# A change to a kernel

A Trainium2 kernel in raw Bass. Each change is traced through the code before it is run; then its result is given, and at the end why.

## The inputs

From the reference program:

~~~python
kernel_name = 'mk_audio_tower_d2_tok_audfeat256_r4_5ba2db'
~~~

The reference program's inputs, by name, type and shape:

~~~text
x: float32 [16, 4, 750]
L0_tok_W1: float32 [64, 4]
L0_tok_b1: float32 [64]
L0_tok_W2: float32 [64, 64]
L0_tok_b2: float32 [64]
L0_tok_W3: float32 [64, 4]
L0_tok_b3: float32 [64]
L0_tok_W4: float32 [64, 64]
L0_tok_b4: float32 [64]
L0_attn_Wq: float32 [64, 64]
L0_attn_Wk: float32 [64, 64]
L0_attn_Wv: float32 [64, 64]
L0_ffn_hl_w: float32 [4, 16, 64]
L0_ffn_hl_b: float32 [4, 16]
L0_ffn_wq: float32 [4, 4, 16, 16]
L0_ffn_wk: float32 [4, 16, 16]
L0_ffn_wv: float32 [4, 16, 16]
L0_ffn_gate_w: float32 [4, 4, 64]
L0_ffn_gate_b: float32 [4, 4]
L0_ffn_ln_g: float32 [16]
L0_ffn_ln_b: float32 [16]
L0_ffn_fc1_w: float32 [16, 16]
L0_ffn_fc1_b: float32 [16]
L0_ffn_fc2_w: float32 [16, 16]
L0_ffn_fc2_b: float32 [16]
L0_ffn_fnorm_g: float32 [16]
L0_ffn_fnorm_b: float32 [16]
L0_ffn_fgate_w: float32 [4, 64]
L1_attn_Wk: float32 [64, 64]
L1_attn_Wq: float32 [64, 64]
L1_attn_Wv: float32 [64, 64]
L1_attn_Wlr: float32 [64, 1]
L1_attn_blr: float32 [1]
L1_attn_Ws: float32 [2, 64, 64]
L1_attn_bs: float32 [2, 64]
L1_ffn_Wq_pk: float32 [64, 512]
L1_ffn_pk_keys: float32 [2, 64, 8, 32]
L1_ffn_Wq: float32 [64, 512]
L1_ffn_keys_table: float32 [32768, 64]
L1_ffn_values_table: float32 [32768, 64]
L1_ffn_Wo: float32 [512, 64]
~~~

## The kernel

This version passes the check below. Parts that the changes do not touch are left out, as marked.

~~~python
import concourse.bass as bass
from concourse import mybir
from contextlib import ExitStack
FP = mybir.dt.float32
BF = mybir.dt.bfloat16
U32 = mybir.dt.uint32
ALU = mybir.AluOpType
ACT = mybir.ActivationFunctionType
AXX = mybir.AxisListType.X
B, CH, L, D = 16, 4, 750, 64
TP, NT = 125, 6
HALF = L // 2
STEPS = 8
NH, NE, HD = 4, 4, 16
# ... lines 15 to 20 left out
def wait_apart(eng, semaphore, value):
    eng.wait_ge(semaphore, value)
    eng.sem_inc(PASSED[eng.engine], 1)
# ... lines 24 to 29 left out
def layernorm(nc, dve, k, src, dst, groups, width, eps, wait_rstd, done, scale=None, shift=None):
# ... lines 31 to 43 left out
    nc.vector.tensor_scalar(var, var, 1.0 / width, eps, ALU.mult, ALU.add).then_inc(k.var_ready, 1)
    wait_rstd()
    if scale is None:
        nc.vector.tensor_tensor(dst, dev, bcast(rstd, width), ALU.mult).then_inc(done, 1)
    else:
# ... lines 49 to 52 left out
        nc.vector.tensor_tensor(dst, dev, shift[0:TP, :].unsqueeze(1).to_broadcast([TP, groups, width]), ALU.add)\
            .then_inc(done, 1)
# ... lines 55 to 59 left out
class Attention:
    def __init__(self, nc, k, sem, name, units):
        self.nc, self.k, self.units = nc, k, units
        self.n = len(units)
        self.nb_second = [sum(u.nb > 3 for u in units[:m]) for m in range(len(units) + 1)]
        self.scores_ready = sem(name + "_scores_ready")
        self.max_ready = sem(name + "_max_ready")
        self.probs_ready = sem(name + "_probs_ready")
        self.first_turned = sem(name + "_first_turned")
        self.second_turned = sem(name + "_second_turned")
        self.first_copied = sem(name + "_first_copied")
        self.second_copied = sem(name + "_second_copied")
        self.out_ready = sem(name + "_out_ready")
    def tensor(self, pe, it, m):
# ... lines 74 to 89 left out
        if 1 <= m <= N:
# ... lines 91 to 99 left out
            if u.nb > 3:
                if n >= 1:
                    pe.wait_ge(self.second_copied, it * self.nb_second[N] + self.nb_second[n])
                for b in range(3, u.nb):
                    last = nc.tensor.transpose(k.T[0:TP, 1, (b - 3) * TP:(b - 2) * TP],
# ... lines 105 to 116 left out
    def vector(self, dve, it, m):
# ... lines 118 to 122 left out
        if 1 <= m <= N and self.units[m - 1].nb > 3:
# ... lines 124 to 129 left out
            nc.vector.tensor_copy(k.PT[n % 2][:, 375:375 + w], k.T[0:TP, 1, 0:w]).then_inc(self.second_copied, 1)
    def scalar(self, act, it, m):
# ... lines 132 to 140 left out
        if 1 <= m <= N:
# ... lines 142 to 144 left out
                act.wait_ge(self.out_ready, it * N + n - 1)
            act.wait_ge(self.first_turned, it * N + m)
# ... lines 147 to 154 stand in the diff
        self.used = sem("a2_probs_used")
        self.outT_ready, self.out_turned, self.kept = sem("a2_outT_ready"), sem("a2_out_turned"), sem("a2_kept")
        self.groups = [(i, n) for i in range(NT) for n in range(NH)]
        self.first_turn = [sum(i + 1 for i, _ in self.groups[:g]) for g in range(len(self.groups) + 1)]
        self.turns = self.first_turn[-1]
# ... lines 160 to 170 left out
        last = nc.tensor.matmul(k.S[u % 2][0:TP, h, hi - lo - TP:hi - lo], k.ident_bf[0:TP, 0:TP],
                                k.causal[0:TP, :], start=False, stop=True)
        last.then_inc(self.scores_ready, 1)
    def turn(self, pe, b, g, j):
        nc, k, t = self.nc, self.k, self.first_turn[g] + j
        if t >= 2:
            pe.wait_ge(self.copied[t % 2], self.copies(b, t - 2))
        if j == 0:
            pe.wait_ge(self.probs_ready, 96 * b + 4 * g + 4)
        for e in range(NE):
            last = nc.tensor.transpose(k.T[0:TP, t % 2, e * TP:(e + 1) * TP],
                                       k.PG[g % 2][:, e * L + j * TP:e * L + (j + 1) * TP], k.ident[0:TP, 0:TP])
        last.then_inc(self.turned, 1)
    def product(self, pe, b, g, j):
        nc, k, t = self.nc, self.k, self.first_turn[g] + j
        i, n = self.groups[g]
# ... lines 187 to 192 stand in the diff
        nc, k = self.nc, self.k
        if i:
            pe.wait_ge(self.kept, NT * b + i)
        pe.wait_ge(self.outT_ready, NT * b + i + 1)
        for e in range(NE):
            last = nc.tensor.transpose(k.MI[0:TP, e * 128:(e + 1) * 128], k.outT[:, e * TP:(e + 1) * TP],
                                       k.ident[:, :])
        last.then_inc(self.out_turned, 1)
    def tensor(self, pe, b):
        N = len(self.groups)
        for g in range(N + 1):
            nb = self.groups[g - 1][0] + 1 if g else 0
            for j in range(max(NE if g < N else 0, nb + 1)):
                if g < N and j < NE:
                    self.scores(pe, b, g, j)
                if j < nb:
                    self.turn(pe, b, g - 1, j)
                if 1 <= j <= nb:
                    self.product(pe, b, g - 1, j - 1)
                if j == 2 and g % NH == 1 and g > NH:
                    self.turn_out(pe, b, g // NH - 1)
        self.turn_out(pe, b, NT - 1)
    def scalar(self, act, b):
        nc, k, N = self.nc, self.k, len(self.groups)
        for g in range(N + 1):
# ... lines 218 to 227 left out
            if g % NH == 0 and g:
                i = g // NH - 1
# ... lines 230 to 232 left out
                nc.scalar.activation(k.outT[:, :], k.PV[:, 0:NE * TP], ACT.Copy).then_inc(self.outT_ready, 1)
    def copy(self, eng, b, g, j, mine):
# ... lines 235 to 240 left out
        dst, src = k.PTG[t % 2][:, :], k.T[0:TP, t % 2, 0:NE * TP]
        if mine:
            nc.vector.tensor_copy(dst, src).then_inc(self.copied[1], 1)
        else:
            nc.scalar.activation(dst, src, ACT.Copy).then_inc(self.copied[0], 1)
    def vector(self, dve, b):
        nc, k, N = self.nc, self.k, len(self.groups)
        for g in range(N + 1):
# ... lines 249 to 256 left out
            if g % NH == 1 and g > NH:
                self.normalise(dve, b, g // NH - 1)
        self.normalise(dve, b, NT - 1)
    def normalise(self, dve, b, i):
# ... lines 261 to 263 left out
        a4 = k.att[:, i, :].rearrange("p (n e d) -> p n e d", n=NH, e=NE)
        nc.vector.tensor_tensor(a4, k.MI[0:TP, :].rearrange("p (e n d) -> p n e d", e=NE, n=NH)[:, :, :, 0:HD],
# ... lines 266 to 272 stand in the diff
    if w <= 500 or w == 750:
        src = scores[0:TP, 0, 0:w] if w <= 500 else scores[0:TP, :, 0:375]
        nc.vector.tensor_reduce(k.nmax[:, u:u + 1], src, AXX if w <= 500 else mybir.AxisListType.XY,
                                ALU.max, negate=True).then_inc(done, 1)
# ... lines 277 to 280 left out
    nc.vector.tensor_reduce(k.nmax[:, u:u + 1], k.mtmp[:, 2 * u:2 * u + 2], AXX, ALU.max, negate=True).then_inc(done, 1)
def exp_rows(nc, k, buf, at, u, w, done):
    bias, scores = k.nmax[:, u:u + 1], k.S[u % 2]
    if w <= 500 or w == 750:
# ... lines 285 to 287 left out
        nc.scalar.activation(dst, src, ACT.Exp, bias=bias, accum_out=k.rsum[:, u:u + 1]).then_inc(done, 1)
        return
    nc.scalar.activation(buf[:, at:at + 375], scores[0:TP, 0, 0:375], ACT.Exp, bias=bias, accum_out=k.rsum[:, u:u + 1])
    nc.scalar.activation(buf[:, at + 375:at + w], scores[0:TP, 1, 0:w - 375], ACT.Exp, bias=bias,
                         accum_out=k.rsum2[:, u:u + 1]).then_inc(done, 1)
class unit:
    def __init__(self, nb, q, keys, value, out, masked):
        self.nb, self.q, self.keys, self.value, self.out, self.masked = nb, q, keys, value, out, masked
# ... lines 296 to 303 left out
def clear(nc, k):
    with nc.Block() as block:
        @block.gpsimd
        def _(pool):
# ... lines 308 to 313 left out
            for m in (k.ident, k.ident_bf):
                nc.gpsimd.affine_select(out=m[:, :], in_=m[:, :], compare_op=ALU.not_equal, fill=1.0,
# ... lines 316 to 334 left out
def load_weights(nc, k, A, sem):
    done = sem("weights_loaded")
# ... lines 337 to 368 left out
    with nc.Block() as block:
        @block.sync
        def _(sp):
            for dst, src in qkv[0::2]:
                sp.dma_start(dst, src).then_inc(done, 16)
            sp.wait_ge(done, 16 * len(qkv))
        @block.scalar
        def _(act):
            for dst, src in qkv[1::2]:
                act.dma_start(dst, src).then_inc(done, 16)
def weight_products(nc, k, sem):
    made, kept = sem("weight_products_made"), sem("weight_products_kept")
    with nc.Block() as block:
        @block.tensor
        def _(pe):
            nc.tensor.matmul(k.PV[0:64, 0:64], k.WkN[:, :], k.WqN[:, :], start=True, stop=True)
            nc.tensor.matmul(k.PV[0:64, 64:128], k.WkT1[:, :], k.WB[0:64, 0:64], start=True, stop=True).then_inc(made, 1)
# ... lines 386 to 408 left out
def build_table(nc, k, A, sem):
# ... lines 410 to 425 left out
    with nc.Block() as block:
        @block.sync
        def _(sp):
            def load(i, q):
                for c, n in ((0, "keys"), (64, "values")):
                    src = A[n].rearrange("(i p j) d -> i p j d", p=128, j=8)[bass.ds(i, 1), :, :, :]
                    sp.dma_start(k.rows_in[q][:, :, c:c + 64], src.rearrange("a p j d -> (a p) j d"))\
                        .then_inc(loaded[q], 16)
# ... lines 434 to 466 left out
        def copies(eng, copy, bank):
            cols = slice(512 * bank, 512 * bank + 512)
            def keep_turned(i, q):
                eng.wait_ge(turned, i + 1)
                copy(k.rows_turned[q][:, cols], k.S[0][:, bank, :]).then_inc(turned_kept, 1)
            def step(i, q):
# ... lines 473 to 478 left out
                copy(k.rows_out[q][:, cols], k.S[1][:, bank, :]).then_inc(mapped_kept, 1)
# ... lines 480 to 482 left out
        def _(act):
            copies(act, lambda dst, src: nc.scalar.activation(dst, src, ACT.Copy), 0)
# ... lines 485 to 487 left out
def tok_and_attention(nc, k, A, sem):
    xs_loaded, tok_products, tok_done = sem("xs_loaded"), sem("tok_products"), sem("tok_steps_done")
    tok_out, h1_ready, xn_ready = sem("tok_out"), sem("h1_ready"), sem("xn1_ready")
    xn_turned, xT_ready, kT_made, kT_ready = sem("xn1_turned"), sem("xT1_ready"), sem("kT1_made"), sem("kT1_ready")
    v_made, v_ready, h2_ready = sem("v1_made"), sem("v1_ready"), sem("h2_ready")
    xn2_ready, xn2_turned, xT2_ready = sem("xn2_ready"), sem("xn2_turned"), sem("xT2_ready")
    h2_stored, xT2_stored = sem("h2_stored"), sem("xT2_stored")
    k.var_ready, k.rstd_ready = sem("p1_var_ready"), sem("p1_rstd_ready")
    INCS = 2 * (STEPS - 1) + 4
    units = [unit(NT, k.xT[:, t * TP:(t + 1) * TP], k.kT[:, :],
                  lambda b: k.V[:, b * 64:(b + 1) * 64], k.PV[0:TP, t * 64:(t + 1) * 64], False) for t in range(NT)]
    att = Attention(nc, k, sem, "a1", units)
# ... lines 500 to 520 stand in the diff
                                                start=True, stop=s == 0)
                        if s:
                            pe.wait_ge(tok_done, b * INCS + 2 * s - 1 + h)
                            last = nc.tensor.matmul(out, k.W2BD[:, :], k.U[(s - 1) % 2][:, h * HALF:(h + 1) * HALF],
# ... lines 525 to 535 stand in the diff
                wait_apart(pe, xT_ready, b + 1)
                for h in range(2):
                    last = nc.tensor.matmul(k.S[1][0:64, h, 0:HALF], k.ATT0[:, :], k.xT[:, h * HALF:(h + 1) * HALF],
                                            start=True, stop=True)
                last.then_inc(kT_made, 1)
                for t in range(NT):
                    last = nc.tensor.matmul(k.MI[0:TP, t * 64:(t + 1) * 64], k.xT[:, t * TP:(t + 1) * TP],
                                            k.WvT[:, :], start=True, stop=True)
                last.then_inc(v_made, 1)
                pe.wait_ge(kT_ready, b + 1)
# ... lines 546 to 558 stand in the diff
                                             k.S[s % 2][:, h, 0:HALF], ACT.Relu).then_inc(tok_done, 1)
                s = STEPS - 1
                act.wait_ge(tok_products, b * 2 * STEPS + 2 * s + 2)
                for h in range(2):
                    nc.scalar.activation(k.UR[0:64, 1 + h * HALF:1 + (h + 1) * HALF],
                                         k.S[1][0:64, h, 0:HALF], ACT.Relu).then_inc(tok_done, 1)
                nc.scalar.activation(k.UR[64:128, 0:HALF - 1], k.S[1][64:128, 1, HALF - 2::-1], ACT.Relu)\
                    .then_inc(tok_done, 1)
                nc.scalar.activation(k.UR[64:128, HALF - 1:L - 1], k.S[1][64:128, 0, HALF - 1::-1], ACT.Relu)\
# ... lines 568 to 582 stand in the diff
                for n in range(2):
                    rsqrt(nc, pool, k, NT, b * 2 + n + 1)
        @block.vector
# ... lines 586 to 591 stand in the diff
                nc.vector.tensor_copy(k.V[:, :], k.MI[0:TP, 0:384]).then_inc(v_ready, 1)
                for m in range(NT + 2):
                    att.vector(dve, b, m)
                inverse_sums(nc, dve, k, 0, NT, False)
                dve.wait_ge(att.out_ready, NT * b + NT)
                nc.vector.tensor_tensor(tiles(k.tmp), tiles(k.PV[0:TP, 0:384]), bcast(k.rinv[:, 0:NT], D), ALU.mult)
                dve.drain()
                dve.wait_ge(h2_stored, 16 * b)
                nc.vector.scalar_tensor_tensor(k.h2[:, :], k.tmp[:, :], D ** -0.5, k.h1[:, :], ALU.mult, ALU.add)\
                    .then_inc(h2_ready, 1)
                dve.drain()
                layernorm(nc, dve, k, tiles(k.h2), tiles(k.xn), NT, D, 1e-5,
                          lambda: dve.wait_ge(k.rstd_ready, 2 * b + 2), xn2_ready)
def tiles(ap, w=D):
    ap = ap if isinstance(ap, bass.AP) else ap[:, :]
    return ap.rearrange("p (t w) -> p t w", w=w)
def halves(ap):
    return ap.rearrange("p (h w) -> p h w", h=2)
def turn(nc, k, src):
    for t in range(NT):
        k.turned_last = nc.tensor.transpose(k.T[0:64, t // 3, (t % 3) * TP:(t % 3 + 1) * TP],
                                            src[:, t * 64:(t + 1) * 64], k.ident[0:TP, 0:TP])
def residuals(nc, k, A, sem):
    loaded, made, kept = sem("resid_x_loaded"), sem("resid_made"), sem("resid_kept")
    with nc.Block() as block:
        @block.sync
        def _(sp):
            for n in range(NH):
                sp.wait_ge(made, n)
                sp.dma_start(k.xT2[0:64, :], k.d_xT2[n]).then_inc(loaded, 16)
        @block.tensor
        def _(pe):
            for n in range(NH):
                pe.wait_ge(loaded, 16 * n + 16)
                pe.wait_ge(kept, n)
                for t in range(NT):
                    last = nc.tensor.matmul(k.MI[0:TP, t * 16:(t + 1) * 16], k.xT2[:, t * TP:(t + 1) * TP],
                                            k.HLT[:, n * 16:(n + 1) * 16], start=True, stop=True)
                last.then_inc(made, 1)
        @block.vector
        def _(dve):
            for n in range(NH):
                dve.wait_ge(made, n + 1)
                nc.vector.tensor_copy(tiles(k.resid)[:, :, n * 16:(n + 1) * 16], tiles(k.MI[0:TP, 0:96], 16))\
# ... lines 636 to 654 left out
def r2_place(k, t):
    bank = (k.S[0][:, 0, :], k.S[0][:, 1, :], k.S[1][:, 0, :])[t // 2]
    return bank[0:TP, (t % 2) * 194:(t % 2 + 1) * 194]
def ffn_and_gradients(nc, k, A, sem):
    h2_loaded, x_loaded, sxT_made, sxT_ready = sem("h2_loaded"), sem("xT2_loaded"), sem("sxT_made"), sem("sxT_ready")
    sx_made, sx_ready, u_made, u_ready = sem("sx_made"), sem("sx_ready"), sem("u_made"), sem("u_ready")
    v_made, v_ready, sxn_ready = sem("v2_made"), sem("v2_ready"), sem("sx_by_head_ready")
    att_turned, attT_ready, gate_made = sem("att_turned"), sem("attT_ready"), sem("gate_made")
    soft_in, soft_exp = sem("soft_in"), sem("soft_exp")
    src_ready, turned, turned_kept = sem("p2_turn_source"), sem("p2_turned"), sem("p2_turned_kept")
    fc1_made, fc2_made, fg_made, r2_made = sem("fc1_made"), sem("fc2_made"), sem("fgate_made"), sem("r2_made")
    g_ready, z1_made, e1_ready, dx_made = sem("x0_ready"), sem("z1_made"), sem("e1_ready"), sem("dx_made")
# ... lines 667 to 673 stand in the diff
        def _(sp):
            def load_x(b):
                sp.dma_start(k.xT2[0:64, :], row(k.d_xT2, b)).then_inc(x_loaded, 16)
            def store(b):
                sp.wait_ge(h3_ready, b + 1)
                sp.dma_start(row(k.d_h3, b), k.h3[:, :]).then_inc(h3_stored, 16)
                sp.wait_ge(turned_kept, TURNS * b + 4)
                sp.dma_start(row(k.d_xT3, b), k.xT3[0:64, :]).then_inc(xT3_stored, 16)
# ... lines 682 to 685 left out
            with sp.Fori(0, B - 1) as b:
                sp.wait_ge(sx_made, b + 1)
                load_x(b + 1)
                store(b)
                load_h2(b + 1)
            store(B - 1)
            sp.wait_ge(h3_stored, 16 * B)
            sp.wait_ge(xT3_stored, 16 * B)
        @block.tensor
        def _(pe):
            def turned_of(b, n, src):
                wait_apart(pe, src_ready, TURNS * b + n)
# ... lines 698 to 715 stand in the diff
                        pe.wait_ge(u_ready, 4 * b + e - 1)
                    for h in range(2):
# ... lines 718 to 725 stand in the diff
                att.tensor(pe, b)
                pe.wait_ge(att.kept, NT * b + NT)
                for c in range(2):
                    for t in range(NT):
                        last = nc.tensor.transpose(k.S[c][:, t // 3, (t % 3) * TP:(t % 3 + 1) * TP],
                                                   k.att[:, t, c * 128:(c + 1) * 128], k.ident[0:TP, 0:TP])
                last.then_inc(att_turned, 1)
                pe.wait_ge(attT_ready, b + 1)
                for t in range(NT):
                    out, cols = k.MI[0:TP, t * 16:(t + 1) * 16], slice(t * TP, (t + 1) * TP)
                    nc.tensor.matmul(out, k.ones[0:1, 0:TP], k.GB[:, :], start=True, stop=False)
# ... lines 737 to 748 stand in the diff
                                            start=True, stop=True)
                last.then_inc(r2_made, 1)
                wait_apart(pe, src_ready, TURNS * b + 5)
                for t in range(NT):
                    last = nc.tensor.transpose(k.T[0:64, t // 3, (t % 3) * TP:(t % 3 + 1) * TP],
                                               k.x1[:, t, 0:64], k.ident[0:TP, 0:TP])
                last.then_inc(turned, 1)
                pe.wait_ge(turned_kept, TURNS * b + 5)
# ... lines 757 to 762 stand in the diff
                                     start=t == 0, stop=t == NT - 1)
                for t in range(NT):
# ... lines 765 to 789 stand in the diff
                nc.scalar.activation(k.soft_exp[:, 0:24], k.soft[:, 0:24], ACT.Exp).then_inc(soft_exp, 1)
                act.wait_ge(xT3_stored, 16 * b)
                keep_turned(b, 4, k.xT3)
                act.wait_ge(r2_made, b + 1)
                for c in range(3):
                    src = (k.S[0][0:TP, 0, :], k.S[0][0:TP, 1, :], k.S[1][0:TP, 0, :])[c][:, 0:388]\
                        .rearrange("p (a w) -> p a w", a=2)
                    nc.scalar.activation(k.G[:, 2 * c:2 * c + 2, :], src, ACT.Copy)
                    last = nc.scalar.activation(k.E0[:, 2 * c:2 * c + 2, 0:64], src[:, :, 65:129], ACT.Exp, scale=-1.0)
                    last = nc.scalar.activation(k.E0[:, 2 * c:2 * c + 2, 64:65], src[:, :, 193:194], ACT.Exp, scale=-1.0)
                last.then_inc(g_ready, 1)
                keep_turned(b, 5, k.xT)
# ... lines 802 to 828 stand in the diff
                softmax4(nc, dve, k, k.MI[0:TP, 0:96].rearrange("p (g e) -> p g e", e=4), 24, soft_in, soft_exp, 2 * b + 1)
                nc.vector.tensor_tensor(k.big[:, :].rearrange("p (a d) -> p a d", d=16),
                                        k.att[:, :, :].rearrange("p t (a d) -> p (t a) d", d=16),
                                        bcast(k.soft[:, 0:96], 16), ALU.mult)
                dve.drain()
                nc.vector.reduce_sum(tiles(k.mix, 16), k.big[:, :].rearrange("p (g e d) -> p g d e", e=NE, d=HD), AXX)
                dve.drain()
                nc.vector.tensor_tensor(k.mix[:, :], k.mix[:, :], k.resid[:, :], ALU.add)
                dve.drain()
                layernorm(nc, dve, k, tiles(k.mix, 16), tiles(k.fx, 16), 24, 16, 1e-8,
# ... lines 839 to 847 stand in the diff
                nc.vector.tensor_tensor(k.mix[:, :], k.mix[:, :], k.fx[:, :], ALU.add)
                dve.drain()
                layernorm(nc, dve, k, tiles(k.mix, 16), tiles(k.fout, 16), 24, 16, 1e-8,
                          lambda: dve.wait_ge(k.rstd_ready, 3 * b + 2), src_ready, k.FNG, k.FNB)
                dve.wait_ge(fg_made, b + 1)
                softmax4(nc, dve, k, k.MI[0:TP, 0:24].rearrange("p (g e) -> p g e", e=4), NT, soft_in, soft_exp, 2 * b + 2)
                nc.vector.tensor_tensor(tiles(k.mix, 16), tiles(k.fout, 16), bcast(k.soft[:, 0:24], 16), ALU.mult)
# ... lines 855 to 859 left out
                layernorm(nc, dve, k, tiles(k.h3), tiles(k.xn), NT, D, 1e-5,
# ... lines 861 to 865 left out
                nc.vector.tensor_scalar_mul(k.alr[:, :].unsqueeze(2), k.E0[:, :, 64:65], 0.1 * 2.0 / D)
                nc.vector.tensor_tensor(tiles(k.silu), z0, s0, ALU.mult)
                dve.drain()
                nc.vector.tensor_tensor(k.x1[:, :, 0:64], x0, tiles(k.silu), ALU.add).then_inc(src_ready, 1)
                slope(nc, dve, tiles(k.d0), s0, tiles(k.silu), tiles(k.tmp))
                dve.wait_ge(e1_ready, b + 1)
                sigmoid_of_exp(nc, dve, k.E1[:, :], k.E1[:, :])
                nc.vector.tensor_tensor(k.silu[:, :], k.MI[0:TP, 0:384], k.E1[:, :], ALU.mult)
                dve.drain()
                nc.vector.tensor_tensor(tiles(k.dx), k.x1[:, :, 0:64], tiles(k.silu), ALU.add)
                dve.drain()
                nc.vector.tensor_tensor(tiles(k.dx), tiles(k.dx), tgt, ALU.subtract)
                dve.drain()
                nc.vector.tensor_tensor(tiles(k.dx), tiles(k.dx), bcast(k.alr[:, :], D), ALU.mult)
# ... lines 880 to 882 left out
                nc.vector.tensor_tensor(k.dx[:, :], k.MI[0:TP, 0:384], k.dx[:, :], ALU.add)
                dve.drain()
                nc.vector.tensor_tensor(k.dz0[:, :], k.dx[:, :], k.d0[:, :], ALU.mult).then_inc(dz0_ready, 1)
# ... lines 886 to 891 stand in the diff
    dve.drain()
    nc.vector.tensor_tensor(dst, dst, tmp, ALU.subtract)
    dve.drain()
def adamw(nc, k, sem):
    squared, rooted, stepped, made = sem("grads_squared"), sem("grads_rooted"), sem("stepped"), sem("wq_w0_made")
    with nc.Block() as block:
# ... lines 898 to 903 left out
        def _(dve):
# ... lines 905 to 918 left out
            nc.vector.tensor_copy(k.R4[0:64, 64:128], k.MI[0:64, 0:64])
            nc.vector.tensor_copy(k.R4[64:65, 64:128], k.NW[64:65, 0:64])
        @block.tensor
        def _(pe):
            pe.wait_ge(stepped, 1)
            nc.tensor.matmul(k.MI[0:64, 0:64], k.WqT1[:, :], k.NW[0:64, 0:64], start=True, stop=True).then_inc(made, 1)
def retrieve(nc, k, A, out, sem):
# ... lines 926 to 930 left out
    with nc.Block() as block:
        @block.sync
        def _(sp):
# ... lines 934 to 937 left out
            def store(b, more):
                sp.wait_ge(h4_ready, b + 1)
                sp.dma_start(tokens(out, b), tiles(k.h4)).then_inc(h4_stored, 16)
                if more:
                    load_h3(b + 1)
                sp.wait_ge(turned_kept, 2 * b + 2)
                sp.dma_start(row(k.d_xT4, b), k.xT2[0:64, :]).then_inc(xT4_stored, 16)
# ... lines 945 to 951 left out
            sp.wait_ge(h4_stored, 16 * B)
            sp.wait_ge(xT4_stored, 16 * B)
        @block.tensor
        def _(pe):
# ... lines 956 to 961 left out
            def rest(b, more):
# ... lines 963 to 965 left out
                k.turned_last.then_inc(turned, 1)
# ... lines 967 to 976 left out
                k.turned_last.then_inc(turned, 1)
# ... lines 978 to 982 left out
        def _(act):
# ... lines 984 to 990 left out
            def rest(b, more):
                act.wait_ge(turned, 2 * b + 1)
                nc.scalar.activation(halves(k.xT[0:64, :]), k.T[0:64, :, 0:HALF], ACT.Copy).then_inc(turned_kept, 1)
                act.wait_ge(z1_made, b + 1)
                nc.scalar.activation(k.E1[:, :], k.MI[0:TP, 0:384], ACT.Exp, scale=-1.0).then_inc(e1_ready, 1)
# ... lines 996 to 1000 left out
                nc.scalar.activation(halves(k.xT2[0:64, :]), k.T[0:64, :, 0:HALF], ACT.Copy).then_inc(turned_kept, 1)
# ... lines 1002 to 1010 left out
        def _(dve):
            with dve.Fori(0, B) as b:
# ... lines 1013 to 1017 left out
                nc.vector.tensor_tensor(tiles(k.q1), k.G[:, :, 0:64], tiles(k.silu), ALU.add).then_inc(src_ready, 1)
# ... lines 1019 to 1029 left out
def product_key_attention(nc, k, out, sem):
# ... lines 1031 to 1040 left out
    att = Attention(nc, k, sem, "a4", units)
    with nc.Block() as block:
        @block.sync
        def _(sp):
# ... lines 1045 to 1047 left out
            def attention_io(g, b, b_last):
                wait_apart(sp, att.out_ready, NT * g)
                sp.dma_start(k.xT[0:64, :], row(k.d_xT4, b)).then_inc(xa_loaded, 16)
                wait_apart(sp, acc_stored, 16 * g)
                sp.dma_start(tiles(k.h4), tokens(out, b)).then_inc(acc_loaded, 16)
                wait_apart(sp, acc_ready, g + 1)
                sp.dma_start(tokens(out, b), tiles(k.h4)).then_inc(acc_stored, 16)
# ... lines 1055 to 1072 left out
        def _(pe):
# ... lines 1074 to 1081 left out
            def attention(g):
                pe.wait_ge(xa_loaded, 16 * g + 16)
                for m in range(NT + 2):
                    if m < NT:
                        pe.wait_ge(kv_ready, NT * g + m)
                        wait_apart(pe, taken, NT * g + m + 1)
                        nc.tensor.transpose(k.MI[0:64, 0:TP], k.kv[:, m * 128:m * 128 + 64], k.ident[0:TP, 0:TP])\
                            .then_inc(kv_turned, 1)
                        pe.wait_ge(kv_ready, NT * g + m + 1)
                    if m == 2:
                        pe.wait_ge(acc_ready, g)
                    att.tensor(pe, g, m)
# ... lines 1094 to 1100 left out
        def _(act):
# ... lines 1102 to 1110 left out
            def attention(g):
                for m in range(NT + 2):
                    if m < NT:
                        act.wait_ge(kv_turned, NT * g + m + 1)
                        nc.scalar.activation(k.kT[0:64, m * TP:(m + 1) * TP], k.MI[0:64, 0:TP], ACT.Copy)\
                            .then_inc(kv_ready, 1)
                    att.scalar(act, g, m)
# ... lines 1118 to 1123 left out
        def _(dve):
# ... lines 1125 to 1211 left out
            def attention(g, more):
                for m in range(NT + 2):
                    if m < NT:
                        dve.wait_ge(gathered[m], 16 * TOPK * (g + 1))
                        prod = k.prod[:, :].rearrange("p (j c) -> p j c", c=128)
                        nc.vector.tensor_tensor(prod, k.rows[m][:, :].rearrange("p (j c) -> p j c", c=128),
                                                bcast(k.w[:, m * TOPK:(m + 1) * TOPK], 128), ALU.mult)
                        dve.drain()
                        if more:
                            take_over(m)
                        nc.vector.reduce_sum(k.kv[:, m * 128:(m + 1) * 128], prod.rearrange("p j c -> p c j"), AXX)\
                            .then_inc(taken, 1)
                        dve.drain()
                    att.vector(dve, g, m)
                inverse_sums(nc, dve, k, 0, NT, True)
                dve.wait_ge(att.out_ready, NT * g + NT)
                nc.vector.tensor_tensor(tiles(k.tmp), tiles(k.PV[0:TP, 0:384]), bcast(k.rinv[:, 0:NT], D), ALU.mult)
                dve.drain()
                dve.wait_ge(acc_loaded, 16 * g + 16)
                nc.vector.tensor_tensor(k.h4[:, :], k.h4[:, :], k.tmp[:, :], ALU.add).then_inc(acc_ready, 1)
                dve.drain()
# ... lines 1233 to 1245 left out
def build(nc, A, out):
    ctx = ExitStack()
    with ctx:
        def sb(name, shape, dt=FP):
            return ctx.enter_context(nc.sbuf_tensor(name, shape, dt))
        def sem(name):
            return ctx.enter_context(nc.semaphore(name))
        def eb(name, shape, dt=FP):
            return early.enter_context(nc.sbuf_tensor(name, shape, dt))
        k = Shared()
        ps = [ctx.enter_context(nc.psum_tensor(f"bank_pair_{i}", [128, 2, 512], FP)) for i in range(3)]
        k.S, k.T = ps[0:2], ps[2]
        k.S2 = ps[1]
        k.PV = ctx.enter_context(nc.psum_tensor("PV", [128, 512], FP))
        k.MI = ctx.enter_context(nc.psum_tensor("MI", [128, 512], FP))
# ... lines 1261 to 1277 left out
        k.HLT = sb("HLT", [128, 64])
        k.WVB = sb("WVB", [128, 64])
# ... lines 1280 to 1306 left out
        k.xT2 = sb("xT2", [128, L])
# ... lines 1308 to 1311 left out
        k.h3 = sb("h3", [TP, NT * D])
        k.h4 = sb("h4", [TP, NT * D])
        k.xn = sb("xn", [TP, NT * D])
        k.tmp = sb("tmp", [TP, NT * D])
        k.V = sb("V", [TP, NT * D])
        k.mix = sb("mix", [TP, NT * D])
        k.fx = sb("fx", [TP, NT * D])
        k.hx = sb("hx", [TP, NT * D])
        k.fout = sb("fout", [TP, NT * D])
        k.live = sb("live", [TP, NT * D])
        k.resid = sb("resid", [TP, NT * D])
        k.silu = sb("silu", [TP, NT * D])
        k.d0 = sb("d0", [TP, NT * D])
        k.dx = sb("dx", [TP, NT * D])
        k.dz0 = sb("dz0", [TP, NT * D])
        k.dz1 = sb("dz1", [TP, NT * D])
        k.E1 = sb("E1", [TP, NT * D])
        k.q1 = sb("q1", [TP, NT * D])
        k.ln_dev = sb("ln_dev", [TP, NT * D])
        k.ln_sq = sb("ln_sq", [TP, NT * D])
# ... lines 1332 to 1345 left out
        k.d_h2 = nc.dram_tensor("d_h2", [B, TP, NT * D], FP).ap()
        k.d_h3 = nc.dram_tensor("d_h3", [B, TP, NT * D], FP).ap()
        k.d_xT2 = nc.dram_tensor("d_xT2", [B, D, L], FP).ap()
        k.d_xT3 = nc.dram_tensor("d_xT3", [B, D, L], FP).ap()
        k.d_xT4 = nc.dram_tensor("d_xT4", [B, D, L], FP).ap()
        early = ctx.enter_context(ExitStack())
        k.xs = eb("xs", [128, L])
        k.U0 = eb("U0", [128, L + 2])
# ... lines 1354 to 1359 stand in the diff
        k.Vp = eb("Vp", [TP, NT, NH, 128])
        room = [eb(f"rows_or_probabilities_{i}", [128, 3 * 1024]) for i in range(2)]
# ... lines 1362 to 1364 left out
        k.PTG = [eb(f"PTG{i}", [TP, NE * TP]) for i in range(2)]
        k.outT = eb("outT", [128, NE * TP])
        k.att = eb("att", [TP, NT, 256])
        k.big = eb("big", [TP, 1536])
        k.soft = eb("soft", [TP, 96])
        k.soft_exp = eb("soft_exp", [TP, 96])
        k.soft_m = eb("soft_m", [TP, 24])
        k.G = eb("G", [TP, NT, 194])
        k.E0 = eb("E0", [TP, NT, 65])
        k.x1 = eb("x1", [TP, NT, 65])
        k.alr = eb("alr", [TP, NT])
# ... lines 1376 to 1451 left out
~~~

## The check

Each version is built for the chip and then run in the instruction-level simulator with its race detector on. The run must end, and the outputs must be finite and agree with the reference within bounds. A version can fail by a data race, a semaphore race, a deadlock, NaN or inf, wrong values, a read of memory that it has not written, or a refusal by the build. The simulator fills memory that was never written with NaN and refuses most reads of bytes that still belong to an earlier tile.

## Change 1, to the kernel above

~~~diff
--- before.py
+++ after.py
@@ -147,8 +147,8 @@
             w = min(3, u.nb) * TP
             nc.scalar.activation(k.PT[n % 2][:, 0:w], k.T[0:TP, 0, 0:w], ACT.Copy).then_inc(self.first_copied, 1)
 class ExpertAttention:
-    def __init__(self, nc, k, sem):
-        self.nc, self.k = nc, k
+    def __init__(self, nc, k, sem, grads_kept):
+        self.nc, self.k, self.grads_kept = nc, k, grads_kept
         self.scores_ready, self.max_ready, self.probs_ready = \
             sem("a2_scores_ready"), sem("a2_max_ready"), sem("a2_probs_ready")
         self.turned, self.copied = sem("a2_turned"), [sem("a2_copied_by_act"), sem("a2_copied_by_dve")]
@@ -187,6 +187,8 @@
         pe.wait_ge(self.copied[t % 2], self.copies(b, t))
         if n == 0 and j == 0 and i:
             pe.wait_ge(self.outT_ready, NT * b + i)
+        if g == 0 and j == 0:
+            pe.wait_ge(self.grads_kept, b)
         nc.tensor.matmul(k.PV[:, 0:NE * TP], k.Vp[:, j, n, :], k.PTG[t % 2][:, :], start=n == 0 and j == 0,
                          stop=n == NH - 1 and j == i).then_inc(self.used, 1)
     def turn_out(self, pe, b, i):
@@ -266,7 +268,7 @@
                                 k.rinv[:, 16 * i:16 * i + 16].rearrange("p (n e) -> p n e", n=NH).unsqueeze(3)
                                 .to_broadcast([TP, NH, NE, HD]), ALU.mult)
         dve.drain()
-        live = k.live[:, i * 64:(i + 1) * 64].rearrange("p (n d) -> p n d", n=NH).unsqueeze(2)\
+        live = k.live_sx[:, i * 64:(i + 1) * 64].rearrange("p (n d) -> p n d", n=NH).unsqueeze(2)\
             .to_broadcast([TP, NH, NE, HD])
         nc.vector.tensor_tensor(a4, a4, live, ALU.mult).then_inc(self.kept, 1)
 def minus_max(nc, dve, k, scores, u, w, done):
@@ -500,21 +502,33 @@
     with nc.Block() as block:
         @block.sync
         def _(sp):
-            with sp.Fori(0, B) as b:
-                sp.wait_ge(tok_out, b)
+            def load(b):
                 sp.dma_start(k.xs[0:4, :], row(A["x"], b)).then_inc(xs_loaded, 16)
                 sp.dma_start(k.xs[4:8, :], row(A["xr"], b)).then_inc(xs_loaded, 16)
+            def store(b):
                 sp.wait_ge(h2_ready, b + 1)
                 sp.dma_start(row(k.d_h2, b), k.h2[:, :]).then_inc(h2_stored, 16)
                 sp.wait_ge(xT2_ready, b + 1)
                 sp.dma_start(row(k.d_xT2, b), k.xT2[0:64, :]).then_inc(xT2_stored, 16)
+            load(0)
+            with sp.Fori(0, B - 1) as b:
+                sp.wait_ge(tok_out, b + 1)
+                load(b + 1)
+                store(b)
+            store(B - 1)
             sp.wait_ge(h2_stored, 16 * B)
             sp.wait_ge(xT2_stored, 16 * B)
         @block.tensor
         def _(pe):
-            with pe.Fori(0, B) as b:
+            def turn_xn2(b):
+                wait_apart(pe, xn2_ready, b + 1)
+                turn(nc, k, k.xn)
+                k.turned_last.then_inc(xn2_turned, 1)
+            def tok(b, after):
                 pe.wait_ge(xs_loaded, 32 * b + 32)
                 for s in range(STEPS):
+                    if s == STEPS - 2 and after:
+                        turn_xn2(b - 1)
                     for h in range(2):
                         out = k.S[s % 2][:, h, 0:HALF]
                         last = nc.tensor.matmul(out, k.WX[:, :], k.xs[:, h * HALF:(h + 1) * HALF],
@@ -525,11 +539,15 @@
                                                     start=False, stop=True)
                         last.then_inc(tok_products, 1)
                 pe.wait_ge(tok_done, b * INCS + INCS)
+                if after:
+                    pe.wait_ge(h2_ready, b)
                 for t in range(NT):
                     out, cols = k.PV[0:TP, t * 64:(t + 1) * 64], slice(t * TP, (t + 1) * TP)
                     nc.tensor.matmul(out, k.xs[:, cols], k.R3[:, :], start=True, stop=False)
                     last = nc.tensor.matmul(out, k.UR[:, cols], k.W4[:, :], start=False, stop=True)
                 last.then_inc(tok_out, 1)
+            def attention(b):
+                pe.wait_ge(xT2_ready, b)
                 wait_apart(pe, xn_ready, b + 1)
                 turn(nc, k, k.xn)
                 k.turned_last.then_inc(xn_turned, 1)
@@ -546,13 +564,22 @@
                 pe.wait_ge(v_ready, b + 1)
                 for m in range(NT + 2):
                     att.tensor(pe, b, m)
-                wait_apart(pe, xn2_ready, b + 1)
-                turn(nc, k, k.xn)
-                k.turned_last.then_inc(xn2_turned, 1)
+            tok(0, False)
+            with pe.Fori(0, B - 1) as b:
+                attention(b)
+                tok(b + 1, True)
+            attention(B - 1)
+            turn_xn2(B - 1)
         @block.scalar
         def _(act):
-            with act.Fori(0, B) as b:
+            def keep_xn2(b):
+                act.wait_ge(xn2_turned, b + 1)
+                act.wait_ge(xT2_stored, 16 * b)
+                nc.scalar.activation(halves(k.xT2[0:64, :]), k.T[0:64, :, 0:HALF], ACT.Copy).then_inc(xT2_ready, 1)
+            def tok(b, after):
                 for s in range(STEPS - 1):
+                    if s == STEPS - 2 and after:
+                        keep_xn2(b - 1)
                     for h in range(2):
                         act.wait_ge(tok_products, b * 2 * STEPS + 2 * s + h + 1)
                         nc.scalar.activation(k.U[s % 2][:, 1 + h * HALF:1 + (h + 1) * HALF],
@@ -568,15 +595,19 @@
                     .then_inc(tok_done, 1)
                 act.wait_ge(tok_out, b + 1)
                 nc.scalar.activation(k.h1[:, :], k.PV[0:TP, 0:384], ACT.Relu).then_inc(h1_ready, 1)
+            def attention(b):
                 act.wait_ge(xn_turned, b + 1)
                 nc.scalar.activation(halves(k.xT[0:64, :]), k.T[0:64, :, 0:HALF], ACT.Copy).then_inc(xT_ready, 1)
                 act.wait_ge(kT_made, b + 1)
                 nc.scalar.activation(halves(k.kT[0:64, :]), k.S[1][0:64, :, 0:HALF], ACT.Copy).then_inc(kT_ready, 1)
                 for m in range(NT + 2):
                     att.scalar(act, b, m)
-                act.wait_ge(xn2_turned, b + 1)
-                act.wait_ge(xT2_stored, 16 * b)
-                nc.scalar.activation(halves(k.xT2[0:64, :]), k.T[0:64, :, 0:HALF], ACT.Copy).then_inc(xT2_ready, 1)
+            tok(0, False)
+            with act.Fori(0, B - 1) as b:
+                attention(b)
+                tok(b + 1, True)
+            attention(B - 1)
+            keep_xn2(B - 1)
         @block.gpsimd
         def _(pool):
             with pool.Fori(0, B) as b:
@@ -586,6 +617,7 @@
         def _(dve):
             with dve.Fori(0, B) as b:
                 dve.wait_ge(h1_ready, b + 1)
+                dve.wait_ge(xn2_turned, b)
                 layernorm(nc, dve, k, tiles(k.h1), tiles(k.xn), NT, D, 1e-5,
                           lambda: dve.wait_ge(k.rstd_ready, 2 * b + 1), xn_ready)
                 dve.wait_ge(v_made, b + 1)
@@ -667,7 +699,7 @@
     dz0_ready, grads_made, grads_kept = sem("dz0_ready"), sem("grads_made"), sem("grads_kept")
     h3_ready, h3_stored, xT3_stored = sem("h3_ready"), sem("h3_stored"), sem("xT3_stored")
     k.var_ready, k.rstd_ready = sem("p2_var_ready"), sem("p2_rstd_ready")
-    att = ExpertAttention(nc, k, sem)
+    att = ExpertAttention(nc, k, sem, grads_kept)
     TURNS = 6
     with nc.Block() as block:
         @block.sync
@@ -698,18 +730,18 @@
                 turn(nc, k, src)
                 k.turned_last.then_inc(turned, 1)
                 pe.wait_ge(turned_kept, TURNS * b + n)
-            def per_tile(weights, width, x, done):
-                for t in range(NT):
-                    last = nc.tensor.matmul(k.MI[0:TP, t * width:(t + 1) * width], x[:, t * TP:(t + 1) * TP],
+            def per_tile(weights, width, x, done, bank=k.MI):
+                for t in range(NT):
+                    last = nc.tensor.matmul(bank[0:TP, t * width:(t + 1) * width], x[:, t * TP:(t + 1) * TP],
                                             weights, start=True, stop=True)
                 last.then_inc(done, 1)
-            with pe.Fori(0, B) as b:
+            def prepare(b):
                 pe.wait_ge(x_loaded, 16 * b + 16)
                 for h in range(2):
                     last = nc.tensor.matmul(k.S[0][:, h, 0:HALF], k.HLP[:, :], k.xT2[:, h * HALF:(h + 1) * HALF],
                                             start=True, stop=True)
                 last.then_inc(sxT_made, 1)
-                per_tile(k.HLT[:, :], 64, k.xT2, sx_made)
+                per_tile(k.HLT[:, :], 64, k.xT2, sx_made, k.PV)
                 pe.wait_ge(sxT_ready, b + 1)
                 for e in range(NE):
                     if e >= 2:
@@ -718,8 +750,10 @@
                         last = nc.tensor.matmul(k.S[(e + 1) % 2][:, h, 0:HALF], k.LB[:, e, :],
                                                 k.sxT[:, h * HALF:(h + 1) * HALF], start=True, stop=True)
                     last.then_inc(u_made, 1)
+            def values(b):
                 pe.wait_ge(sx_ready, b + 1)
-                per_tile(k.WVB[:, :], 64, k.sxT, v_made)
+                per_tile(k.WVB[:, :], 64, k.sxT, v_made, k.PV)
+            def batch(b, more):
                 pe.wait_ge(u_ready, 4 * b + 4)
                 pe.wait_ge(v_ready, b + 1)
                 pe.wait_ge(sxn_ready, b + 1)
@@ -737,12 +771,18 @@
                     nc.tensor.matmul(out, k.UT[:, 0, cols], k.GW[:, 0, :], start=False, stop=False)
                     last = nc.tensor.matmul(out, k.UT[:, 1, cols], k.GW[:, 1, :], start=False, stop=True)
                 last.then_inc(gate_made, 1)
+                if more:
+                    prepare(b + 1)
                 turned_of(b, 1, k.fx)
                 per_tile(k.FC1[:, :], 64, k.xT, fc1_made)
+                if more:
+                    values(b + 1)
                 turned_of(b, 2, k.hx)
                 per_tile(k.FC2[:, :], 64, k.xT, fc2_made)
                 turned_of(b, 3, k.fout)
                 per_tile(k.FG[:, :], 4, k.xT, fg_made)
+                if more:
+                    pe.wait_ge(u_ready, 4 * b + 8)
                 turned_of(b, 4, k.xn)
                 for t in range(NT):
                     last = nc.tensor.matmul(r2_place(k, t), k.xT3[:, t * TP:(t + 1) * TP], k.R2[:, :],
@@ -757,6 +797,8 @@
                 per_tile(k.WB[:, 64:128], 64, k.xT, z1_made)
                 turned_of(b, 6, k.dz1)
                 per_tile(k.W1Tr[:, :], 64, k.xT, dx_made)
+                if more:
+                    pe.wait_ge(v_ready, b + 2)
                 pe.wait_ge(dz0_ready, b + 1)
                 for t in range(NT):
                     nc.tensor.matmul(k.PV[0:65, 0:64], k.G[:, t, 0:65], k.dz0[:, t * 64:(t + 1) * 64],
@@ -765,25 +807,33 @@
                     last = nc.tensor.matmul(k.PV[0:65, 64:128], k.x1[:, t, :], k.dz1[:, t * 64:(t + 1) * 64],
                                             start=t == 0, stop=t == NT - 1)
                 last.then_inc(grads_made, 1)
-                pe.wait_ge(grads_kept, b + 1)
+            prepare(0)
+            values(0)
+            with pe.Fori(0, B - 1) as b:
+                batch(b, True)
+            batch(B - 1, False)
         @block.scalar
         def _(act):
             def keep_turned(b, n, dst):
                 act.wait_ge(turned, TURNS * b + n)
                 nc.scalar.activation(halves(dst[0:64, :]), k.T[0:64, :, 0:HALF], ACT.Copy).then_inc(turned_kept, 1)
-            with act.Fori(0, B) as b:
+            def prepare(b):
                 act.wait_ge(sxT_made, b + 1)
                 nc.scalar.activation(halves(k.sxT[:, :]), k.S[0][:, :, 0:HALF], ACT.Copy).then_inc(sxT_ready, 1)
                 for e in range(NE):
                     act.wait_ge(u_made, 4 * b + e + 1)
                     nc.scalar.activation(halves(k.UT[:, e, :]), k.S[(e + 1) % 2][:, :, 0:HALF], ACT.Copy)\
                         .then_inc(u_ready, 1)
+            def batch(b, more):
                 att.scalar(act, b)
                 act.wait_ge(att_turned, b + 1)
                 nc.scalar.activation(halves(k.UT[:, 0, :]), k.S[0][:, :, 0:HALF], ACT.Copy)
                 nc.scalar.activation(halves(k.UT[:, 1, :]), k.S[1][:, :, 0:HALF], ACT.Copy).then_inc(attT_ready, 1)
                 act.wait_ge(soft_in, 2 * b + 1)
                 nc.scalar.activation(k.soft_exp[:, 0:96], k.soft[:, 0:96], ACT.Exp).then_inc(soft_exp, 1)
+                if more:
+                    act.wait_ge(gate_made, b + 1)
+                    prepare(b + 1)
                 for n in (1, 2, 3):
                     keep_turned(b, n, k.xT)
                 act.wait_ge(soft_in, 2 * b + 2)
@@ -802,27 +852,40 @@
                 act.wait_ge(z1_made, b + 1)
                 nc.scalar.activation(k.E1[:, :], k.MI[0:TP, 0:384], ACT.Exp, scale=-1.0).then_inc(e1_ready, 1)
                 keep_turned(b, 6, k.xT)
+            prepare(0)
+            with act.Fori(0, B - 1) as b:
+                batch(b, True)
+            batch(B - 1, False)
         @block.gpsimd
         def _(pool):
-            with pool.Fori(0, B) as b:
+            def keys_by_head(b):
                 wait_apart(pool, sxT_ready, b + 1)
                 for n in range(NH):
                     p = slice(32 * n, 32 * n + 16)
                     last = nc.gpsimd.tensor_copy(k.sxn[p, n, :], k.sxT[p, :])
                 last.then_inc(sxn_ready, 1)
+            def batch(b, more):
                 rsqrt(nc, pool, k, NT * NH, 3 * b + 1)
+                if more:
+                    keys_by_head(b + 1)
                 rsqrt(nc, pool, k, NT * NH, 3 * b + 2)
                 rsqrt(nc, pool, k, NT, 3 * b + 3)
+            keys_by_head(0)
+            with pool.Fori(0, B - 1) as b:
+                batch(b, True)
+            batch(B - 1, False)
         @block.vector
         def _(dve):
-            with dve.Fori(0, B) as b:
+            def keep_live(b):
                 dve.wait_ge(sx_made, b + 1)
-                nc.vector.tensor_scalar(k.live[:, :], k.MI[0:TP, 0:384], 0.0, None, ALU.not_equal).then_inc(sx_ready, 1)
+                nc.vector.tensor_scalar(k.live_sx[:, :], k.PV[0:TP, 0:384], 0.0, None, ALU.not_equal).then_inc(sx_ready, 1)
+            def keep_values(b):
                 dve.wait_ge(v_made, b + 1)
                 for n in range(NH):
                     last = nc.vector.tensor_copy(k.Vp[:, :, n, 32 * n:32 * n + 16],
-                                                 tiles(k.MI[0:TP, 0:384])[:, :, 16 * n:16 * n + 16])
+                                                 tiles(k.PV[0:TP, 0:384])[:, :, 16 * n:16 * n + 16])
                 last.then_inc(v_ready, 1)
+            def batch(b, more):
                 att.vector(dve, b)
                 dve.drain()
                 dve.wait_ge(gate_made, b + 1)
@@ -839,9 +902,13 @@
                           lambda: dve.wait_ge(k.rstd_ready, 3 * b + 1), src_ready, k.LNG, k.LNB)
                 nc.vector.tensor_scalar(k.live[:, :], k.fx[:, :], 0.0, None, ALU.not_equal)
                 dve.drain()
+                if more:
+                    keep_live(b + 1)
                 dve.wait_ge(fc1_made, b + 1)
                 nc.vector.scalar_tensor_tensor(k.hx[:, :], k.MI[0:TP, 0:384], 0.0, k.live[:, :], ALU.max, ALU.mult)\
                     .then_inc(src_ready, 1)
+                if more:
+                    keep_values(b + 1)
                 dve.wait_ge(fc2_made, b + 1)
                 nc.vector.tensor_tensor(k.mix[:, :], k.MI[0:TP, 0:384], k.live[:, :], ALU.mult)
                 dve.drain()
@@ -886,6 +953,11 @@
                 dve.wait_ge(grads_made, b + 1)
                 nc.vector.tensor_tensor(k.grads[:, :], k.grads[:, :], k.PV[0:65, 0:128], ALU.add).then_inc(grads_kept, 1)
                 dve.drain()
+            keep_live(0)
+            keep_values(0)
+            with dve.Fori(0, B - 1) as b:
+                batch(b, True)
+            batch(B - 1, False)
 def slope(nc, dve, dst, s, silu, tmp):
     nc.vector.tensor_tensor(tmp, silu, s, ALU.mult)
     nc.vector.tensor_tensor(dst, silu, s, ALU.add)
@@ -1354,6 +1426,7 @@
         k.U1 = eb("U1", [128, L + 2])
         k.UR = eb("UR", [128, L + 2])
         k.U = [k.U0, k.U1]
+        k.live_sx = eb("live_sx", [TP, NT * D])
         k.sxT = eb("sxT", [128, L])
         k.UT = eb("UT", [128, NE, L])
         k.sxn = eb("sxn", [128, NH, L])
~~~

### Trace

1. The diff, hunk by hunk.
- `ExpertAttention` gains `grads_kept`; `product` waits `grads_kept >= b` at g=0, j=0; `normalise` reads `k.live_sx`.
- Phase 1: SP loads `xs` ahead; PE and ACT split into `tok`/`attention`; `turn_xn2`/`keep_xn2` of b−1 move to step s=6 of tok(b); new waits on `h2_ready`, `xT2_ready`, `xn2_turned`. Touches `k.T`, `k.PV`, `k.xn`, `k.xs`, `k.xT2`.
- Phase 2 PE: `prepare`, `values`, `batch`; sx and v products move from `k.MI` to `k.PV`; new waits `u_ready >= 4b+8`, `v_ready >= b+2`; the closing `grads_kept >= b+1` wait is removed.
- Phase 2 ACT, Pool, DVE: `prepare`, `keys_by_head`, `keep_live`, `keep_values` run one batch ahead.
- New SBUF tile `live_sx` [125, 384] fp32, 1536 bytes per partition; the total cannot be formed.

2. Phase 1, `k.xs`. SP waits `tok_out >= b+1` before `load(b+1)`; `tok_out` rides on the last tok matmul, and the Trainium skill, "PSUM — Partial Sum Buffer", states that matmuls complete in program order. tok(1) needs `xs_loaded >= 64`, given after `tok_out >= 1`. Can store(b) block a load that it depends on? store(0) waits `xT2_ready >= 1`, produced in tok(1), and load(1) is issued before it. load(2) comes after store(0) and is needed only by tok(2). No cycle forms.

3. Phase 1, `k.T` and `k.xn`. turn_xn2(0) writes T in tok(1). The attention(0) copies out of T are awaited before the product matmuls, and `xn2_ready` follows DVE's `out_ready >= 6`. `keep_xn2(0)` reads T; attention(1) waits `xT2_ready >= 1` before turning again. DVE overwrites `xn` for batch 1 after `xn2_turned >= 1`. Deadlock at s=6? PE waits `xn2_ready >= 1`, which needs ACT's attention(0), issued before ACT's tok(1). ACT's `keep_xn2(0)` waits `xn2_turned >= 1`; PE's s=6 step 0 needs `tok_done >= 18+11`, from ACT s=5, earlier than `keep_xn2`. `xT2_stored >= 16b`: keep_xn2(1) needs store(0), which needs only `h2_ready >= 1` and `xT2_ready >= 1`. The last trip turns xn2(15) after attention(15). Counts hold.

4. Phase 1, `k.PV`. tok(b) writes PV after `h2_ready >= b`; DVE's PV read precedes a `dve.drain()` and then `h2_ready`. `k.S[0]` at s=0 of tok(1) follows the attention(0) exp reads, which PE awaits through `probs_ready` before its transposes; those lines are left out.

5. Phase 2, `prepare(b+1)` on S and UT. PE writes `S[0]` after `attT_ready >= b+1`, which marks ACT's copies of both S pairs. e=0 writes `S[1]`; e=1 writes `S[0]` after `sxT_ready >= b+2`; e=2,3 wait `u_ready`. ACT writes `UT[:, e]` after `gate_made >= b+1`. The r2 matmuls write S after `u_ready >= 4b+8`. `sxT` is rewritten after `sxT_made >= b+2`, behind `sxn_ready >= b+1` and values(b). Pool rewrites `sxn` after `sxT_ready >= b+2`, behind all score matmuls of b. SP's load_x(b+1) waits `sx_made >= b+1`, the last `xT2` read, and precedes store(b). Each reuse has its wait.

6. Phase 2, PV chain for b=0. ACT's last `outT` copy reads PV; turn_out(5) waits `outT_ready >= 6` before prepare(1) writes PV[0:125, 0:384]. keep_live(1) reads after `sx_made >= 2`; values(1) waits `sx_ready >= 2`; keep_values(1) reads after `v_made >= 2`; the gradient matmuls wait `v_ready >= 2`. DVE adds PV into `grads` after `grads_made >= 1`; product(0,0) of batch 1 waits `grads_kept >= 1`. The gradient group starts with `start=t == 0`, so old written-bits do not matter. On the last trip `v_ready >= 16` was awaited at batch start.

7. The removed `pe.wait_ge(grads_kept, b + 1)` also ordered the end of batch b against the start of batch b+1. Early PE work of batch 1: scores into S, turns into T, no MI write until turn_out(0), which follows product(0,0). S was last read by ACT before `g_ready`; PE's `src_ready >= 5` follows DVE's use of `x0`. T was last read by keep_turned(0, 6), awaited by `turned_kept >= 6`. DVE's MI read into `dx` precedes a drain and `dz0_ready`. `G`, `x1`, `dz0`, `dz1` are rewritten far later, behind `grads_made`. The removal is covered.

8. PSUM bank pairs made concurrent by the move. keep_live(1) and keep_values(1) read PV while PE writes MI or T, other banks. ACT reads PV only in `att.scalar(b+1)`, behind products that wait `v_ready >= b+2`. PE's gate matmuls write MI, softmax reads MI while prepare writes S and PV. No two engines meet in one bank.

9. `live_sx`. First written by keep_live(0) before batch(0); read by `normalise`, a DVE instruction. Does the write reach the first read in order? normalise(0) contains `dve.drain()` before the multiply by `live`. The rewrite in keep_live(1) comes after `att.vector` and a drain. `k.live` is written from `fx` in each batch, drained, then read by `hx`; its previous reader is the `mix` multiply, followed by a drain. `Vp` rewritten by keep_values(1): its readers, the products of batch 0, precede `v_made >= 2` on PE. Ordered.

10. Deadlock in batch(0). PE prepare(1) waits `sxT_ready >= 2`; ACT reaches its prepare after `soft_in >= 1`, which needs only `gate_made >= 1`. DVE waits `rstd_ready >= 1`; Pool's rsqrt(1) comes before keys_by_head(1). PE turned_of(0,1) waits `src_ready >= 1`; DVE keep_live(1) needs `sx_made >= 2`, already given. values(1) waits `sx_ready >= 2`, raised before `hx`. keep_values(1) waits `v_made >= 2`; PE issues it before turned_of(0,2). Every wait is reachable.

11. Semaphore ordering on new waits. Could increments run past a wait? Each new wait is a `>=` on a counter from one producer in order. `x_loaded` has one DMA in flight. `xs_loaded` is awaited at the full 32 per batch, and load(b+1) is gated behind `tok_out`. Pool's `sxT_ready` wait keeps `wait_apart`. `bank=k.MI` as a default argument binds the handle already allocated in `build`; `load(0)` passes a plain integer to `row`, whose lines are left out, as `store(B - 1)` already does in phase 2. Loop bodies now appear twice per engine, which adds instructions only.

12. Weighing. No certain fault was found. The riskiest new accesses are the PV reuse chain, closed by `sx_ready`, `v_ready >= b+2` and `grads_kept >= b`, and the T reuse closed by `pe.wait_ge(xT2_ready, b)`. Remaining risk lies in left-out attention lines and SBUF space. The forecast is a pass.

Verdict before the run: it passes the check (chance of passing: 72 in 100).

### Result

The version failed with a data race.

~~~text
RaceCondition: Serialization hazard (Pool instruction with Q7 core 2 reading SBUF partitions 32-47 then Pool instruction with Q7 core 0 reading SBUF partitions 32-47): the earlier instruction is Pool instruction #52 and engine Pool is only synchronized with Pool instructions through #51 when the current instruction issues; two Q7 cores both reading, or both writing, the same 16 SBUF partitions at the same time can corrupt data and hang the Pool engine (seen on trn2 hardware). Make the Pool engine wait for the earlier instruction's completion before it issues the current one.
Earlier instruction:
I-5440 :  PL TensorTensor wait:S[p2_var_ready]>=R[Pool_tmp_5437] out=[dt.float32@ln_rstd_set:[[24, 125], [1, 24]]] in=[dt.float32@ln_var_set:[[24, 125], [1, 24]], dt.float32@minus_half_set:[[1, 125], [0, 24]]] op=AluOpType.pow  update:S[p2_rstd_ready]++1
Current instruction:
I-5446 :  PL TensorCopy out=[dt.float32@sxn_set+96750:[[3000, 16], [1, 750]]] in=[dt.float32@sxT_set+24000:[[750, 16], [1, 750]]] 
~~~

## Trying a fix

The current copy reads `sxT_set+24000`, partition 24000/750 = 32, and writes `sxn_set+96750` = 32·3000 + 750, so n is 1. Its operand starts at partition 32, so core 0 takes 32-47. The earlier `pow`, instruction #52, starts at partition 0, so core 2 reads 32-47. Pool is synchronized only through #51. The change set this off by moving `keys_by_head(b + 1)` behind `rsqrt(..., 3 * b + 1)`: `sxT_ready` no longer follows DVE's wait on that rsqrt. A repair needs a wait on its own increment, `rstd_ready >= 3b+1`, or an explicit drain before the copies. The same slip lies behind them: `rsqrt(..., 3 * b + 2)` follows copies that nothing on DVE's path has awaited; `sxn_ready >= b+2` closes it. `keys_by_head(0)` stays covered through PE's `sxn_ready` wait.

~~~diff
--- before.py
+++ after.py
@@ -868,5 +868,7 @@
                 rsqrt(nc, pool, k, NT * NH, 3 * b + 1)
                 if more:
+                    pool.wait_ge(k.rstd_ready, 3 * b + 1)
                     keys_by_head(b + 1)
+                    pool.wait_ge(sxn_ready, b + 2)
                 rsqrt(nc, pool, k, NT * NH, 3 * b + 2)
                 rsqrt(nc, pool, k, NT, 3 * b + 3)
~~~

Both waits count increments that Pool itself issued earlier, so they cannot deadlock, and each later increment of either semaphore follows the wait in Pool's program order. The counts are one per `rsqrt` and one per `keys_by_head`. No memory is added. The remaining risk is a fault later in phase 2 or in the unprinted phases that the early stop hid; the PV, S and T chains recounted look ordered. Chance of passing: 82 in 100.

The patched version passed the check.

The run confirms that the two waits together clear the reported pair and that both waits are met; the patched version was not run on a chip. Each wait orders a real overlap of cores, so the patch cures the fault. No run tested `pool.wait_ge(sxn_ready, b + 2)` alone, so its need rests on the code. Given up is the overlap of neighbouring Pool instructions across cores; the look-ahead of `keys_by_head` stays.

## Why change 1 failed

The rule comes from the message: two Q7 cores may not read, or write, the same 16 partitions unsynchronized. In the passing kernel `sxT_ready` followed `pe.wait_ge(grads_kept, b + 1)`, behind DVE's `rstd_ready` waits.

On trn2, such a meeting has been seen to corrupt data and hang the engine, as the message says; whether it occurs depends on timing, and this version was not run on a chip.

The trace in hindsight. No step checked the moved Pool copies against their neighbours on Pool for completion order. Step 10 saw the pair, "Pool's rsqrt(1) comes before keys_by_head(1)", but used it only for deadlock. Step 5 wrote "Pool rewrites `sxn` after `sxT_ready >= b+2`" and "Each reuse has its wait"; both hold for the buffers, but the step looked only at shared buffers, and the hazard needs none.

The printed code gave the means: the copies work on `slice(32 * n, 32 * n + 16)` directly after an rsqrt on Pool, and tracing `sxT_ready >= b+2` backwards reaches `gate_made` and `soft_in`, never `rstd_ready >= 3b+1`. The body of `rsqrt` is left out; the message shows its span of 125 partitions. The warning of the Trainium skill, "GPSIMD Engine Reference", that consecutive Pool instructions are no barrier between Q7 cores was not consulted.

Step 12 put the remaining risk in "left-out attention lines and SBUF space"; the fault lay in printed lines, and the patched version passed with both unchanged. The count 18+11 in step 3 is right. The trace named no second fault.

To carry over. When a change gives a Pool instruction new neighbours on Pool, count the Q7 cores of each operand from its start partition. Where different cores would both read, or both write, the same 16 partitions, check that a drain or a semaphore chain through the earlier instruction's completion separates the two, on both sides of the moved instruction, even when they share no tensor.
